# A change to a kernel

A Trainium2 kernel in raw Bass. Each change is traced through the code before it is run; then its result is given, and at the end why.

## The inputs

The reference program's inputs, by name, type and shape:

~~~text
L0_attn_hidden_states: float32 [2, 512, 256]
L0_attn_Wq: float32 [256, 2048]
L0_attn_Wk: float32 [256, 2048]
L0_attn_Wv: float32 [256, 2048]
L0_attn_Wo: float32 [2048, 256]
L0_attn_bo: float32 [256]
L0_ffn_router_w: float32 [256, 8]
L0_ffn_gate_w: float32 [8, 256, 256]
L0_ffn_up_w: float32 [8, 256, 256]
L0_ffn_down_w: float32 [8, 256, 256]
L0_ffn_shared_gate_w: float32 [256, 256]
L0_ffn_shared_up_w: float32 [256, 256]
L0_ffn_shared_down_w: float32 [256, 256]
L1_attn_Wqkv: float32 [256, 384]
L1_attn_bqkv: float32 [384]
L1_attn_Wo: float32 [256, 256]
L1_attn_bo: float32 [256]
L1_ffn_router_w: float32 [256, 8]
L1_ffn_gate_w: float32 [8, 256, 256]
L1_ffn_up_w: float32 [8, 256, 256]
L1_ffn_down_w: float32 [8, 256, 256]
L1_ffn_shared_gate_w: float32 [256, 256]
L1_ffn_shared_up_w: float32 [256, 256]
L1_ffn_shared_down_w: float32 [256, 256]
~~~

## The kernel

This version passes the check below. Parts that the changes do not touch are left out, as marked.

~~~python
from contextlib import ExitStack
import concourse.bass as bass
from concourse import mybir
F32 = mybir.dt.float32
F32R = mybir.dt.float32r
BF16 = mybir.dt.bfloat16
I32 = mybir.dt.int32
U32 = mybir.dt.uint32
ALU = mybir.AluOpType
ACT = mybir.ActivationFunctionType
AX = mybir.AxisListType
P = 128
B, S, D = 2, 512, 256
NT = B * S // P
TB = S // P
KC = D // P
# ... lines 17 to 21 left out
CH = SL // P
# ... lines 23 to 25 left out
NR = NT + E - 1
NSF = 7
NXG = 8
NU = NT + NR
def routed(u):
    return u - NSF if NSF <= u < NSF + NR else None
def shared_tile(u):
    return u if u < NSF else u - NR
NQ, NKV, HD = 32, 8, 8
# ... lines 35 to 42 stand in the diff
def build(nc, a, out):
    ctx = ExitStack()
    with ctx:
        def sem(name):
            return ctx.enter_context(nc.semaphore(name))
        def at(name, shape, dt, where):
            n = 1
            for d in shape[1:]:
                n *= d
            size = n * (2 if dt == BF16 else 4)
            t = nc.alloc_sbuf_tensor_at(name, shape, dt, offset=where[0])
            where[0] += (size + 31) // 32 * 32
            assert where[0] <= LIMIT, (name, where[0], LIMIT, here[0])
            return t
# ... lines 57 to 63 left out
        xn = xn_id[:, :, 0:D]
        in_xT = [here[0]]
        xT = at("xT", [P, KC, B * S], F32, here)
        in_y, l1_in_y = [here[0]], [here[0]]
        y = at("y", [P, NT, D], F32, here)
        ident = at("ident", [P, P], F32, here)
        identb = at("identb", [P, P], BF16, here)
        ones = at("ones", [P, P], F32, here)
# ... lines 72 to 89 left out
        zeros = at("zeros", [P, D], F32, here)
# ... lines 91 to 118 left out
        me = [here[0]]
        w_gu = at("w_gu", [P, E, KC, 2 * F], F32, me)
        in_wd = me[0]
# ... lines 122 to 136 left out
        cnt = at("cnt", [P, E], F32, me)
        cmp = at("cmp", [P, E, E], F32, me)
        tiles_of = at("tiles_of", [P, E], F32, me)
        tiles_end = at("tiles_end", [P, E], F32, me)
        row0 = at("row0", [P, E], F32, me)
        place = at("place", [P, NT, E], F32, me)
        slot_f = at("slot_f", [P, NT], F32, me)
        slot = at("slot", [P, NT], U32, me)
        past = at("past", [P, 16, E], F32, me)
# ... lines 146 to 175 stand in the diff
        routed_y = [nc.dram_tensor(f"routed_y{l}", [NR + B * S, D], F32).ap() for l in range(2)]
        x_loaded = sem("x_loaded")
        small_loaded = sem("small_loaded")
        consts = sem("consts")
        const_casts = sem("const_casts")
        zeroed = sem("zeroed")
        var_ready, rstd_ready = ([sem(f"{n}_{of}") for of in "xy"] for n in ("var_ready", "rstd_ready"))
        dve_chain = sem("dve_chain")
        xn_ready, xT_made, xT_ready = sem("xn_ready"), sem("xT_made"), sem("xT_ready")
        numbered = sem("numbered")
        x_summed = sem("x_summed")
        last_summed = sem("last_summed")
        stored = sem("stored")
        w_loaded = {n: sem(f"w_loaded_{n}") for n in ("k", "q", "v", "o")}
        w_hi_ready, w_lo_ready = ({n: sem(f"w_{p}_{n}") for n in "kq"} for p in ("hi", "lo"))
        split_hi, split_lo, xT_lo_ready = sem("split_hi"), sem("split_lo"), sem("xT_lo_ready")
        product = sem("product")
# ... lines 193 to 197 left out
        out_done = sem("out_done")
        y_ready = sem("y_ready")
        pool_chain = sem("pool_chain")
        def per_layer(name):
            return [sem(f"{name}{l}") for l in range(2)]
# ... lines 203 to 205 left out
        rank_read, logits_read = per_layer("rank_read"), per_layer("logits_read")
        slot_ready, expert_ready = per_layer("slot_ready"), per_layer("expert_ready")
        best_ready, score_ready, scaled = per_layer("best_ready"), per_layer("score_ready"), per_layer("scaled")
        scattered = per_layer("scattered")
        xg_loaded = [[sem(f"xg_loaded{l}_{i}") for i in range(NXG)] for l in range(2)]
        xgT_made, xgT_ready = per_layer("xgT_made"), per_layer("xgT_ready")
        gu_made, silu_ready, h_ready = per_layer("gu_made"), per_layer("silu_ready"), per_layer("h_ready")
        hT_made, hT_ready = per_layer("hT_made"), per_layer("hT_ready")
        d_made, yr_ready = per_layer("d_made"), per_layer("yr_ready")
# ... lines 215 to 224 stand in the diff
        av_done, oT_ready, att_ready = sem("av_done"), sem("oT_ready"), sem("att_ready")
        attT_made, proj_made = sem("attT_made"), sem("proj_made")
        att0_copied, att1_copied = sem("att0_copied"), sem("att1_copied")
# ... lines 228 to 258 left out
        def load(eng, dst, src, s):
            return eng.dma_start(dst, src).then_inc(s, 16)
        def sync_program(sp):
# ... lines 262 to 264 left out
            cols = {n: a[f"L0_attn_W{n}"].rearrange("(c p) n -> p c n", p=P) for n in "kqv"}
            rows = a["L0_attn_Wo"].rearrange("(j p) n -> p j n", p=P)
# ... lines 267 to 312 left out
        def sp_moe(sp, l):
# ... lines 314 to 316 left out
            for e in range(E):
                for i, n in enumerate(("gate", "up")):
                    load(sp, w_gu[:, e, :, i * F:(i + 1) * F], a[f"{pre}{n}_w"][e].rearrange("(c p) f -> p c f", p=P),
                         moe_w[l])
                load(sp, w_d[:, e], a[f"{pre}down_w"][e].rearrange("(c p) f -> p c f", p=P), moe_w[l])
            sp.wait_ge(scattered[l], 16 * NT)
            def fetch(r):
                if r >= NXG:
                    sp.wait_ge(yr_stored[l][(r - NXG) % 4], 16 * ((r - NXG) // 4 + 1))
                load(sp, xg[r % NXG][:], sorted_x[l][r * P:(r + 1) * P, :], xg_loaded[l][r % NXG])
# ... lines 327 to 334 stand in the diff
            rows = routed_y[l][NR:, :].rearrange("(t p) d -> p t d", p=P)
            for t in range(0, NT, 2):
                load(sp, y[:, t:t + 2, :], rows[:, t:t + 2, :], gathered[l][t // 2])
        N_CONSTS = 14
        def gpsimd_program(pool):
            g = nc.gpsimd
            count = [0]
            def link(ins):
                count[0] += 1
                ins.then_inc(pool_chain, 1)
                pool.wait_ge(pool_chain, count[0])
            def weight_lo(n, s):
                full, hi, lo = {"k": (wk_f, wk_hi, wk_lo), "q": (wq_f, wq_hi, wq_lo)}[n]
# ... lines 348 to 350 left out
                g.tensor_tensor(lo[:], full[:], hi[:].bitcast(F32), ALU.subtract).then_inc(w_lo_ready[n], 1)
# ... lines 352 to 365 left out
            for t in range(TB):
                ins = g.affine_select(out=pick[:], in_=pick[:], compare_op=ALU.not_equal, fill=1.0, base=-32 * t,
# ... lines 368 to 393 left out
        def pool_rstd(pool, of, p, half):
            sl = slice(half * TB, (half + 1) * TB)
# ... lines 396 to 399 left out
            pool.wait_ge(rstd_ready[of], 2 * n + 1)
            nc.gpsimd.tensor_tensor(shift[of][:, sl], nmean[of][:, sl], rstd[of][:, sl],
                                    ALU.mult).then_inc(rstd_ready[of], 1)
# ... lines 403 to 416 stand in the diff
                sl = slice(half * TB, (half + 1) * TB)
                pool.wait_ge(split_hi, half + 1)
                g.tensor_tensor(xn_lo[:, sl], xn[:, sl], xn_hi[:, sl].bitcast(F32), ALU.subtract).then_inc(split_lo, 1)
            pool.wait_ge(split_lo, 2)
            for b in range(B):
                for zero in (nk[b], rec_hi[b], rec_lo[b]):
                    g.memset(zero[:].bitcast(F32), 0.0).then_inc(rec_zeroed, 1)
            for s in range(NS):
                for b in range(B):
                    pool.wait_ge(dve_done, dve_through(s, ("K", b, TB - 1)))
                    hi, lo = k_hi[b][:].bitcast(F32), k_lo[b][:].bitcast(F32)
                    if s or b:
                        pool.wait_ge(product, made(s, ("S", 0, 0)) if b else made(s - 1, ("S", 1, 0)))
# ... lines 430 to 440 left out
        def pool_moe(pool, l):
# ... lines 442 to 451 left out
            if l == 0:
                pool_l1(pool)
            for r in range(NR):
# ... lines 455 to 460 stand in the diff
            def link(ins):
                count[0] += 1
                ins.then_inc(dve_chain, 1)
                dve.wait_ge(dve_chain, count[0])
            def mark(ins):
                count[0] += 1
                ins.then_inc(dve_chain, 1)
            def settle():
                dve.wait_ge(dve_chain, count[0])
            dve.wait_ge(consts, 4)
            v.tensor_copy(identb[:], ident[:]).then_inc(const_casts, 1)
# ... lines 472 to 474 left out
            def stats(src, half, make=None, y_before=0):
                of = int(src is y)
                tiles = range(half * TB, (half + 1) * TB)
# ... lines 478 to 492 left out
            def close_x(p, half):
# ... lines 494 to 496 left out
                for t in range(half * TB, (half + 1) * TB):
                    ins = v.scalar_tensor_tensor(x[:, t, :], y[:, t, :], rstd[1][:, t:t + 1], x[:, t, :],
# ... lines 499 to 515 left out
            def turn_lo(i):
                dve.wait_ge(xT_ready, i + 1)
                cols = slice(i * 256, (i + 1) * 256)
# ... lines 519 to 539 left out
        def dve_l0(dve, link, mark, settle):
# ... lines 541 to 544 left out
            for s, n in BY_DVE:
                kind, b, i = n
# ... lines 547 to 580 left out
                elif kind == "KVO":
                    ins = v.tensor_tensor(kvo_lo[b][:, 2 * i:2 * i + 2], pt[:].rearrange("p (j m) -> p j m", j=2),
                                          kvo_hi[b][:, 2 * i:2 * i + 2].bitcast(F32), ALU.subtract)
                else:
                    ins = v.tensor_tensor(q[b][:, i], q[b][:, i], pt[:], ALU.mult)
# ... lines 586 to 591 left out
        def dve_moe(dve, link, l):
# ... lines 593 to 631 left out
            for i in range(NU + 2):
# ... lines 633 to 637 left out
                if i >= 2:
# ... lines 639 to 643 left out
                    dst = y_shared[:, shared_tile(u), :] if r is None else yr[r % 4][:]
# ... lines 645 to 651 left out
        def scalar_program(act):
            def turn(p, i):
                act.wait_ge(xT_made, 4 * p + i + 1)
                cols = slice(i * 256, (i + 1) * 256)
                dst = xT_hi if p == 0 else xT
                nc.scalar.activation(dst[:, :, cols], ps[i if p else 4 + i][:].rearrange("p (c n) -> p c n", c=KC),
                                     ACT.Copy).then_inc(xT_ready, 1)
            def weight_hi(n, s):
                full, hi = {"k": (wk_f, wk_hi), "q": (wq_f, wq_hi)}[n]
# ... lines 661 to 664 left out
                nc.scalar.activation(hi[:], full[:], ACT.Copy).then_inc(w_hi_ready[n], 1)
            def normalise(p):
                for half in range(2):
                    if p == 0 and half == 1:
                        weight_hi("k", 0)
                    act.wait_ge(rstd_ready[0], 2 * (2 * p + half + 1))
# ... lines 671 to 678 stand in the diff
                        act.wait_ge(last_summed, t + 1)
                        act.wait_ge(rstd_ready[1], 2 * (2 * p + t // TB + 1))
                    nc.scalar.activation(x[:, t, :], x[:, t, :], ACT.Identity,
                                         bias=shift[1][:, t:t + 1]).then_inc(x_summed, 1)
            normalise(0)
            weight_hi("q", 0)
            for s, n in PRODUCTS:
                kind, b, i = n
                pt = bank(s, n)
                if (s, n) in BY_ACT:
                    act.wait_ge(product, made(s, n))
                    if kind == "K":
                        if s:
                            act.wait_ge(ksum_ready, (s - 1) * B + b + 1)
                        nc.scalar.activation(k_hi[b][:, i], pt[:], ACT.Relu).then_inc(act_done, 1)
                    elif kind == "G":
                        nc.scalar.activation(kx[:, i], pt[:], ACT.Copy).then_inc(act_done, 1)
                    elif kind == "Q":
                        if s:
                            act.wait_ge(q_lo_ready, ((s - 1) * B + b) * CH + i + 1)
                        nc.scalar.activation(q[b][:, i], pt[:], ACT.Relu).then_inc(act_done, 1)
                    else:
                        nc.scalar.activation(kvo_hi[b][:, 2 * i:2 * i + 2],
                                             pt[:].rearrange("p (j m) -> p j m", j=2), ACT.Copy).then_inc(act_done, 1)
                elif kind == "BC":
                    act.wait_ge(dve_done, dve_through(s, n))
                    nc.scalar.activation(q_hi[b][:, i], q[b][:, i], ACT.Copy).then_inc(q_hi_ready, 1)
                if s + 1 < NS and n == ("K", 1, TB - 1):
                    weight_hi("k", s + 1)
                if s + 1 < NS and n == ("Q", 1, CH - 1):
# ... lines 709 to 729 stand in the diff
            nc.scalar.activation(score[:], best[:], ACT.Sigmoid).then_inc(score_ready[l], 1)
            for i in range(-2, NU + 1):
                if 0 <= i < NU:
                    act.wait_ge(gu_made[l], i + 1)
                    if i >= 2:
                        act.wait_ge(h_ready[l], i - 1)
                    nc.scalar.activation(sg[i % 2][:], ps[2 + i % 2][:, 0:F], ACT.Silu).then_inc(silu_ready[l], 1)
                if 1 <= i:
# ... lines 738 to 741 left out
                    nc.scalar.activation(hT[u % 2][:], ps[4 + u % 2][:, 0:F].rearrange("p (c n) -> p c n", c=FC),
                                         ACT.Copy).then_inc(hT_ready[l], 1)
                r = i + 2 - NSF
                if 0 <= r < NR:
                    act.wait_ge(xgT_made[l], r + 1)
                    if r >= 2:
                        act.wait_ge(gu_made[l], i + 1)
                    nc.scalar.activation(xgT[r % 2][:], ps[r % 2][:, 0:D].rearrange("p (c n) -> p c n", c=KC),
# ... lines 750 to 759 stand in the diff
                            last = nc.tensor.transpose(ps[i if p else 4 + i][:, c * 256 + t % 2 * P:c * 256 + (t % 2 + 1) * P],
                                                       xn[:, t, c * P:(c + 1) * P], ident[:])
                    last.then_inc(xT_made, 1)
# ... lines 763 to 772 stand in the diff
            def out_mm(s, b, t, j):
                o = acc[b][t // 2][:, t % 2 * D:(t % 2 + 1) * D]
                tok = slice(t * P, (t + 1) * P)
                return split_mm(o, (q_hi[b][:, j, tok], q_lo[b][:, j, tok]), (kvo_hi[b][:, j], kvo_lo[b][:, j]),
                                start=(s == 0 and j == 0 and t % 2 == 0), stop=(s == NS - 1 and j == CH - 1),
                                skip_group_check=True)
            for s, n in STREAM:
                kind, b, i = n
                if kind == "OUT":
                    if i % 2 == 0:
                        pe.wait_ge(dve_done, dve_through(s, ("KVO", b, i // 2)))
                    pe.wait_ge(q_lo_ready, (s * B + b) * CH + i + 1)
# ... lines 785 to 832 left out
                elif kind == "N":
                    pe.wait_ge(dve_done, dve_through(s, ("S", b, 0)))
                    pe.wait_ge(act_done, act_through(s, ("Q", b, CH - 1)))
                    for j in range(CH):
                        for t in range(TB):
                            last = mm(pt[t * 32:(t + 1) * 32, 0:P], nk[b][:, j * 32:(j + 1) * 32],
                                      q[b][:, j, t * P:(t + 1) * P], start=(j == 0), stop=(j == CH - 1),
                                      skip_group_check=True)
# ... lines 841 to 850 left out
        def pe_moe(pe, l):
            mm = nc.tensor.matmul
# ... lines 853 to 922 left out
            for i in range(NU + 2):
# ... lines 924 to 927 left out
                if 1 <= i <= NU:
# ... lines 929 to 933 left out
                    experts[r] = pe.value_load(expert[0:1, r:r + 1], min_val=0, max_val=E - 1)
                    turn_rows(r)
# ... lines 936 to 1001 stand in the diff
                            if what[0] != "o":
                                copy_turn(what)
                    if 0 <= d < STEPS:
                        act.wait_ge(s2_made, d * GH + j + 1)
                        nc.scalar.activation(pr[d % 3][:, j], ps[4 + j % 2], ACT.Exp, scale=SCALE).then_inc(exp_ready, 1)
            for t in range(TB, NT):
# ... lines 1008 to 1147 stand in the diff
                    pe.wait_ge(max_read, 2 * STEPS)
                    if t >= 2:
                        pe.wait_ge(att0_copied, t - 1)
                    into = ps[t % 2]
                else:
                    pe.wait_ge(att_ready, NG)
                    into = ps[t]
                for c in range(KC):
                    last = nc.tensor.transpose(into[:, c * P:(c + 1) * P], xn[:, t, c * P:(c + 1) * P], ident[:])
                last.then_inc(attT_made, 1)
            def project(t):
# ... lines 1159 to 1162 left out
                else:
                    pe.wait_ge(att1_copied, t - TB + 1)
                for c in range(KC):
# ... lines 1166 to 1188 stand in the diff
                    project(c - PROJ_AT - 1)
            for t in range(TB, NT):
                turn_att(t)
            for t in range(TB, NT):
# ... lines 1193 to 1232 stand in the diff
                if t == 0 and n >= 2:
                    dve.wait_ge(max_ready, n - 1)
# ... lines 1235 to 1252 stand in the diff
            def copy_att(t):
                dve.wait_ge(attT_made, t + 1)
# ... lines 1255 to 1270 stand in the diff
                    l1_y(c - PROJ_AT - 1)
                if c == PROJ_AT + TB:
                    close_y(2, 0, lambda t: None)
# ... lines 1274 to 1276 left out
        def _(eng):
            sync_program(eng)
        @block.gpsimd
        def _(eng):
            gpsimd_program(eng)
        @block.vector
        def _(eng):
            vector_program(eng)
        @block.scalar
        def _(eng):
            scalar_program(eng)
        @block.tensor
        def _(eng):
# ... lines 1290 to 1309 left out
~~~

## The check

Each version is built for the chip and then run in the instruction-level simulator with its race detector on. The run must end, and the outputs must be finite and agree with the reference within bounds. A version can fail by a data race, a semaphore race, a deadlock, NaN or inf, wrong values, a read of memory that it has not written, or a refusal by the build. The simulator fills memory that was never written with NaN and refuses most reads of bytes that still belong to an earlier tile. The race detector takes semaphore waits and drains, with what follows from them, as order. Queue order serves between TensorE's matmuls and transposes, except in the row-tile case below; on another engine it does not order a compute instruction's write after an earlier compute instruction's read, whatever the distance. It also counts as data races, when nothing orders them, two engines on one PSUM bank and 32-partition quadrant, reads included; two matmuls from different row tiles of one tiling mode into one bank and quadrant; and two Pool instructions in which different Q7 cores both read or both write the same 16 partitions, the cores being counted from each operand's start partition. A wait on an engine's compute instruction covers its earlier compute instructions. Most reads of SBUF or PSUM bytes last written under another tensor's name are refused, padding included.

## Change 1, to the kernel above

~~~diff
--- before.py
+++ after.py
@@ -35,8 +35,10 @@
 GH = NQ // NKV
 QKV = HD * (NQ + 2 * NKV)
 KEND = HD * (NQ + NKV)
-HW = 64
-MAXAT = 6 * HD
+HW = 32
+NKT = B * NKV // GH
+Q_AT, K_AT, LO_AT = (0, 1), (0, 2), (2, 1)
+MAXAT, MAXN = 3 * HD, 3
 VW = 32
 NG = B * NKV
 SCALE = float(1.0 / HD ** 0.5)
@@ -146,30 +148,24 @@
         expert_f = at("expert_f", [P, 16], F32, me)
         expert = at("expert", [P, 16], I32, me)
         l1 = [here[0]]
-        l1_first = [l1[0]]
-        rest0 = [at(f"rest0_{i}", [P, TB, KEND], F32, l1) for i in range(2)]
-        ks0 = at("ks0", [P, TB, NKV, 2, P], BF16, l1)
-        assert l1[0] <= in_wd
-        pr = [at(f"pr{i}", [P, GH, S], F32, l1_first) for i in range(3)]
-        l1[0] = max(l1[0], l1_first[0])
+        pr = [at(f"pr{i}", [P, GH, S], F32, l1) for i in range(3)]
         qkv = at("qkv", [P, NT, QKV], F32, l1)
-        part = [[at(f"part{b}_{i}", [P, TB, KEND], BF16, l1) for i in range(3)] for b in range(B)]
         oT = at("oT", [P, S], F32, l1)
-        kT = [at(f"kT{b}", [P, NKV, 2, S], BF16, l1) for b in range(B)]
-        assert l1[0] >= me[0]
-        qs = [at(f"qs{b}", [P, TB, NQ, HW], BF16, l1) for b in range(B)]
-        ks1 = at("ks1", [P, TB, NKV, 2, P], BF16, l1)
+        kT = [at(f"kT{n}", [P, S], F32R, l1) for n in range(NKT)]
+        l1[0] = max(l1[0], me[0])
+        qs = [at(f"qs{b}", [P, TB, NQ, HW], F32, l1) for b in range(B)]
+        ks = [at(f"ks{b}", [P, TB, NKV, HW], F32, l1) for b in range(B)]
         vals = at("vals", [P, NT, NKV, VW], F32, l1)
-        bqkv = at("bqkv", [P, QKV], F32, l1)
+        bqkv, bqkv_in = (at(n, [P, QKV], F32, l1) for n in ("bqkv", "bqkv_in"))
+        wqkv_in = at("wqkv_in", [P, KC, QKV], F32, l1)
         wqkv = at("wqkv", [P, KC, QKV], F32, l1)
         wo1 = at("wo1", [P, KC, D], F32, l1)
-        rest1 = [at(f"rest1_{i}", [P, TB, KEND], F32, l1) for i in range(2)]
         mx = [at(f"mx{i}", [P, TB, GH], F32, l1) for i in range(2)]
         mr = [at(f"mr{i}", [P, TB, GH], F32, l1) for i in range(2)]
+        mp = at("mp", [P, MAXN, TB * GH], BF16, l1)
         dn = at("dn", [P, TB, GH], F32, l1)
-        rest, ks = [rest0, rest1], [ks0, ks1]
-        qT1 = [at(f"qT1_{i}", [P, 2, S], BF16, l1_in_y) for i in range(2)]
-        qT2 = [at(f"qT2_{i}", [P, 2, S], BF16, l1_in_y) for i in range(2)]
+        qT1 = [at(f"qT1_{i}", [P, S], F32R, l1_in_y) for i in range(2)]
+        qT2 = [at(f"qT2_{i}", [P, S], F32R, l1_in_y) for i in range(2)]
         psum = ctx.enter_context(nc.psum_tensor("psum", [P, 8 * 512], F32))
         ps = [psum[:, i * 512:(i + 1) * 512] for i in range(8)]
         sorted_x = [nc.dram_tensor(f"sorted_x{l}", [NR * P, D + 1], F32).ap() for l in range(2)]
@@ -215,10 +211,10 @@
         yr_stored = [[sem(f"yr_stored{l}_{i}") for i in range(4)] for l in range(2)]
         gathered = [[sem(f"gathered{l}_{t}") for t in range(0, NT, 2)] for l in range(2)]
         qkv_made, qkv_ready, turn_copied = (sem(n) for n in ("qkv_made", "qkv_ready", "turn_copied"))
-        q_stacked, k_stacked = per_layer("q_stacked"), per_layer("k_stacked")
-        ks0_consts, l1_consts = sem("ks0_consts"), sem("l1_consts")
+        k_hi_made, q_hi_made, k_stacked, q_stacked = (per_layer(n) for n in ("k_hi_made", "q_hi_made", "k_stacked", "q_stacked"))
+        l1_consts, l1_ordered = sem("l1_consts"), sem("l1_ordered")
+        vals_ready = sem("vals_ready")
         l1_loaded = sem("l1_loaded")
-        part_ready = [sem(f"part_ready{hh}") for hh in range(2)]
         turned = sem("turned")
         s1_made, max_read, max_ready = sem("s1_made"), sem("max_read"), sem("max_ready")
         s2_made, exp_ready = sem("s2_made"), sem("exp_ready")
@@ -327,8 +323,8 @@
             for r in range(NR):
                 fetch(r)
             if l == 0:
-                load(sp, wqkv[:], a["L1_attn_Wqkv"].rearrange("(c p) n -> p c n", p=P), l1_loaded)
-                load(sp, bqkv[:], a["L1_attn_bqkv"].partition_broadcast(P), l1_loaded)
+                load(sp, wqkv_in[:], a["L1_attn_Wqkv"].rearrange("(c p) n -> p c n", p=P), l1_loaded)
+                load(sp, bqkv_in[:], a["L1_attn_bqkv"].partition_broadcast(P), l1_loaded)
                 load(sp, wo1[:], a["L1_attn_Wo"].rearrange("(c p) n -> p c n", p=P), l1_loaded)
             for i in range(4):
                 sp.wait_ge(yr_stored[l][i], 16 * len([r for r in range(NR) if r % 4 == i]))
@@ -403,14 +399,25 @@
         def pool_l1(pool):
             g = nc.gpsimd
             g.memset(vals[:], 0.0).then_inc(l1_consts, 1)
-            g.memset(ks[1][:].bitcast(F32), 0.0).then_inc(l1_consts, 1)
             for b in range(B):
-                g.memset(qs[b][:, :, :, MAXAT:HW].bitcast(F32), 0.0).then_inc(l1_consts, 1)
-            pool.wait_ge(l1_consts, 4)
-            for ver in range(2):
-                at_ = ver * HW + MAXAT
-                g.memset(ks[1][:, :, :, ver, at_:at_ + 3], 1.0).then_inc(l1_consts, 1)
+                g.memset(ks[b][:, :, :, MAXAT:HW], 0.0).then_inc(l1_consts, 1)
+                g.memset(qs[b][:, :, :, MAXAT:HW], 0.0).then_inc(l1_consts, 1)
+            pool.wait_ge(l1_consts, 5)
+            for b in range(B):
+                g.memset(ks[b][:, :, :, MAXAT:MAXAT + MAXN], 1.0).then_inc(l1_consts, 1)
             g.memset(vals[:, :, :, HD:HD + 1], 1.0).then_inc(l1_consts, 1)
+        L1_CONSTS = 8
+        def order_heads(pool):
+            g = nc.gpsimd
+            pool.wait_ge(l1_loaded, 48)
+            rows = [(wqkv[:, c], wqkv_in[:, c]) for c in range(KC)] + [(bqkv[:], bqkv_in[:])]
+            for to, src in rows:
+                for s_ in range(2):
+                    cols = slice(s_ * NQ // 2 * HD, (s_ + 1) * NQ // 2 * HD)
+                    g.tensor_copy(to[:, cols].rearrange("p (h r d) -> p r h d", r=GH, d=HD),
+                                  src[:, cols].rearrange("p (r h d) -> p r h d", r=GH, d=HD)).then_inc(l1_ordered, 1)
+                g.tensor_copy(to[:, NQ * HD:], src[:, NQ * HD:]).then_inc(l1_ordered, 1)
+        L1_ORDERED = 3 * (KC + 1)
         def pool_l0(pool, link, weight_lo):
             g = nc.gpsimd
             for half in range(2):
@@ -455,6 +462,8 @@
                 pool.wait_ge(yr_ready[l], NSF + r + 1)
                 g.indirect_dma_start(routed_y[l][:, :], bass.IndirectOffsetOnAxis(
                     ap=xg[r % NXG][:, D:D + 1].bitcast(U32), axis=0), yr[r % 4][:], None).then_inc(yr_stored[l][r % 4], 16)
+            if l == 0:
+                order_heads(pool)
         def vector_program(dve):
             v = nc.vector
             count = [0]
@@ -671,8 +680,9 @@
                     for t in range(half * TB, (half + 1) * TB):
                         nc.scalar.activation(xn[:, t, :], x[:, t, :], ACT.Identity, bias=shift[0][:, t:t + 1],
                                              scale=rstd[0][:, t:t + 1]).then_inc(xn_ready, 1)
-                    turn(p, 2 * half)
-                    turn(p, 2 * half + 1)
+                    if p != 2 or half == 0:
+                        turn(p, 2 * half)
+                        turn(p, 2 * half + 1)
             def complete(p):
                 for t in range(NT):
                     if p == BLOCKS - 1:
@@ -709,21 +719,11 @@
                     weight_hi("q", s + 1)
             for p in range(1, BLOCKS):
                 normalise(p)
-                complete(p - 1)
                 if p == 2:
-                    act_l1(act)
+                    act_l1(act, turn, complete)
                 else:
+                    complete(p - 1)
                     act_moe(act, p // 2)
-                if p == 1:
-                    act.wait_ge(gu_made[0], NU)
-                    nc.scalar.activation(ks0[:].bitcast(F32).rearrange("p t g v n -> p (t g v n)").rearrange(
-                        "p (r d) -> p r d", d=D), zeros[:].unsqueeze(1).to_broadcast([P, TB * NKV * P // D, D]),
-                        ACT.Copy).then_inc(ks0_consts, 1)
-                    act.wait_ge(ks0_consts, 1)
-                    for ver in range(2):
-                        at_ = ver * HW + MAXAT
-                        nc.scalar.activation(ks0[:, :, :, ver, at_:at_ + 3], ones[:, 0:TB * NKV * 3].rearrange(
-                            "p (t g i) -> p t g i", t=TB, g=NKV), ACT.Copy).then_inc(ks0_consts, 1)
             complete(BLOCKS - 1)
         def act_moe(act, l):
             act.wait_ge(best_ready[l], 1)
@@ -750,10 +750,10 @@
                                          ACT.Copy).then_inc(xgT_ready[l], 1)
         def tensor_program(pe):
             mm = nc.tensor.matmul
-            def turn_x(p):
+            def turn_x(p, parts=range(4)):
                 if p == 0:
                     pe.wait_ge(consts, 4)
-                for i in range(4):
+                for i in parts:
                     for t in (2 * i, 2 * i + 1):
                         pe.wait_ge(xn_ready, NT * p + t + 1)
                         for c in range(KC):
@@ -763,10 +763,11 @@
             turn_x(0)
             pe_l0(pe)
             for p in range(1, BLOCKS):
-                turn_x(p)
                 if p == 2:
-                    pe_l1(pe)
+                    turn_x(p, range(2))
+                    pe_l1(pe, turn_x)
                 else:
+                    turn_x(p)
                     pe_moe(pe, p // 2)
         def pe_l0(pe):
             mm = nc.tensor.matmul
@@ -936,66 +937,74 @@
                 if i >= 2:
                     down(i - 2)
         STEPS = NG * TB
-        LAG = 7
+        LAG = 6
         PROJ_AT = STEPS + 1
         PROJ_BANK = [ps[2 + t % 2] for t in range(TB)] + ps[TB:NT]
-        QKV_BANK = (4, 5, 6, 0, 1, 2, 3, 4)
-        K1_AT = (11, 15, 19, 23, 27, 31, 35, 39)
+        QKV_BANK = (4, 5, 6, 7, 4, 5, 4, 5)
         def turns_at(c):
-            items = []
-            if c < TB:
-                items.append(("k", 0, TB + c))
-            if c in K1_AT:
-                items.append(("k", 1, K1_AT.index(c)))
-            if c % TB == 0 and c // TB + 1 < NG:
-                items.append(("q1", 0, c // TB + 1))
-            if c % TB == 1 and 0 <= (c - 5) // TB < NG:
-                items.append(("q2", 0, (c - 5) // TB))
-            if c % TB == 2 and 0 <= (c - 14) // TB < NG:
-                items.append(("o", 0, (c - 14) // TB))
-            return items
-        END = STEPS + 12
-        FIRST = [("k", 0, t) for t in range(TB)] + [("q1", 0, 0)]
+            if c % TB == 0:
+                what = ("o", (c - 12) // TB)
+            elif c % TB == 1:
+                what = ("q2", (c - 5) // TB)
+            elif c % TB == 2:
+                what = ("q1", c // TB + 1)
+            else:
+                what = ("k", (c + 5) // 16 if (c + 5) % 16 == 0 else NG)
+            return [what] if 0 <= what[1] < (NKT if what[0] == "k" else NG) else []
+        END = STEPS + LAG + 3
+        FIRST = [("k", 0), ("q1", 0)]
         TURNS = FIRST + [x_ for c_ in range(END) for x_ in turns_at(c_)]
         BY_READER = {"act": [x_ for x_ in TURNS if x_[0] != "o"], "dve": [x_ for x_ in TURNS if x_[0] == "o"]}
         def turn_no(what):
             return TURNS.index(what) + 1
         def turn_bank(n):
-            return ps[(7, 5, 6, 7, 5)[n] if n < len(FIRST) else 7]
-        LAST_IN_BANK = {3: 0, 4: 1, 5: 3}
+            return ps[6] if n == 0 else ps[7]
         def wait_read(eng, what):
             if what[0] == "o":
                 eng.wait_ge(att_ready, BY_READER["dve"].index(what) + 1)
             else:
                 eng.wait_ge(turn_copied, BY_READER["act"].index(what) + 1)
-        def act_l1(act):
+        def heads_of(ap, d=HD):
+            return ap.rearrange("p (h d) -> p h d", d=d)
+        def places(tile, b, t, at_):
+            first, n = at_[0], 2 if at_ != LO_AT else 1
+            step = at_[1] - at_[0] if n == 2 else 1
+            return tile[b][:, t].rearrange("p h (n d) -> p h n d", d=HD)[:, :, first:first + (n - 1) * step + 1:step, :]
+        def stack_hi(b, t, kind):
+            tile, n, at_, first = (qs, NQ, Q_AT, 0) if kind == "q" else (ks, NKV, K_AT, NQ * HD)
+            return nc.scalar.activation(
+                places(tile, b, t, at_).bitcast(F32R),
+                heads_of(qkv[:, b * TB + t, first:first + n * HD]).unsqueeze(2).to_broadcast([P, n, 2, HD]), ACT.Copy)
+        def stack_lo(eng, b, t, kind):
+            tile, n, first, hi, lo = (qs, NQ, 0, 0, 2) if kind == "q" else (ks, NKV, NQ * HD, 0, 1)
+            return eng.tensor_tensor(tile[b][:, t, :, lo * HD:(lo + 1) * HD],
+                                     heads_of(qkv[:, b * TB + t, first:first + n * HD]),
+                                     tile[b][:, t, :, hi * HD:(hi + 1) * HD], ALU.subtract)
+        def act_l1(act, turn_copy, complete):
             def copy_turn(what):
-                kind, b, i = what
+                kind, n = what
                 act.wait_ge(turned, turn_no(what))
-                turned_ = turn_bank(TURNS.index(what)).bitcast(BF16)
-                if kind == "k":
-                    half, t = i // TB, i % TB
-                    dst, src = kT[b][:, half * 4:half * 4 + 4, :, t * P:(t + 1) * P], turned_.rearrange(
-                        "p (g w n) -> p g w n", g=4, w=2)
-                else:
-                    dst, src = (qT1 if kind == "q1" else qT2)[i % 2][:], turned_.rearrange("p (i n) -> p i n", i=2)
-                nc.scalar.activation(dst, src, ACT.Copy).then_inc(turn_copied, 1)
-            def query_stack(hh, i):
-                act.wait_ge(part_ready[hh], i + 1)
-                for t in range(TB):
-                    stack_queries(nc.scalar, 0, t, i, HALVES[hh]).then_inc(q_stacked[0], 1)
-            for i in range(3):
-                query_stack(0, i)
-                copy_turn(FIRST[i])
-            for what in FIRST[3:]:
+                dst = kT[n] if kind == "k" else (qT1 if kind == "q1" else qT2)[n % 2]
+                nc.scalar.activation(dst[:], turn_bank(TURNS.index(what)), ACT.Copy).then_inc(turn_copied, 1)
+            def hi_parts(b, t):
+                act.wait_ge(qkv_ready, b * TB + t + 1)
+                stack_hi(b, t, "k").then_inc(k_hi_made[b], 1)
+                stack_hi(b, t, "q").then_inc(q_hi_made[b], 1)
+            act.wait_ge(l1_consts, L1_CONSTS)
+            for t in range(TB):
+                hi_parts(0, t)
+            for what in FIRST:
                 copy_turn(what)
+            turn_copy(2, 2)
+            turn_copy(2, 3)
             for c in range(END):
                 d = c - LAG
-                if c < 6 and c % 2 == 1:
-                    query_stack(1, c // 2)
-                if 0 <= d < STEPS:
-                    if d >= 3:
-                        act.wait_ge(av_done, d - 2)
+                if 1 <= c <= TB:
+                    hi_parts(1, c - 1)
+                if c == TB:
+                    complete(1)
+                if d >= 3 and d < STEPS:
+                    act.wait_ge(av_done, d - 2)
                 for j in range(GH):
                     if j == 2:
                         for what in turns_at(c):
@@ -1008,140 +1017,114 @@
                 act.wait_ge(attT_made, t + 1)
                 nc.scalar.activation(xT[:, :, t * P:(t + 1) * P],
                                      ps[t][:, 0:D].rearrange("p (c n) -> p c n", c=KC), ACT.Copy).then_inc(att1_copied, 1)
-        HALVES = (slice(0, NQ // 2), slice(NQ // 2, NQ))
-        QUERY_AT = ((0, 3), (3, 2), (5, 1))
-        def stack_queries(eng, b, t, i, heads=slice(0, NQ)):
-            at_, n = QUERY_AT[i]
-            nh = heads.stop - heads.start
-            dst = qs[b][:, t, heads, at_ * HD:(at_ + n) * HD].rearrange("p h (n d) -> p h n d", d=HD)
-            src = part[b][i][:, t, heads.start * HD:heads.stop * HD].rearrange(
-                "p (h d) -> p h d", d=HD).unsqueeze(2).to_broadcast([P, nh, n, HD])
-            if eng is nc.scalar:
-                return eng.activation(dst, src, ACT.Copy)
-            return eng.tensor_copy(dst, src)
-        def stack_keys(eng, b, ver, at_, i):
-            return eng.tensor_copy(ks[b][:, :, :, ver, ver * HW + at_ * HD:ver * HW + (at_ + 1) * HD],
-                                   part[b][i][:, :, NQ * HD:].rearrange("p t (g d) -> p t g d", d=HD))
-        KEY_PARTS = (0, 1, 2, 0, 1, 0)
         def pool_l1_loop(pool, link):
             g = nc.gpsimd
-            b = 1
-            def split(k, tiles, cols):
-                i = k // 2
-                src = qkv[:, b * TB + tiles.start:b * TB + tiles.stop, cols] if i == 0 else rest[b][i - 1][:, tiles, cols]
-                if k % 2 == 0:
-                    link(g.tensor_copy(part[b][i][:, tiles, cols], src))
-                else:
-                    link(g.tensor_tensor(rest[b][i][:, tiles, cols], src, part[b][i][:, tiles, cols], ALU.subtract))
-            SPLIT, STACK = 5, 2 * len(KEY_PARTS)
-            STEPS_OF = (SPLIT, STACK, SPLIT * TB, 3 * TB)
-            def prepare(k):
-                if k < SPLIT:
-                    return split(k, slice(0, TB), slice(NQ * HD, KEND))
-                k -= SPLIT
-                if k < STACK:
-                    ver, at_ = divmod(k, len(KEY_PARTS))
-                    return stack_keys(g, b, ver, at_, KEY_PARTS[at_]).then_inc(k_stacked[b], 1)
-                k -= STACK
-                if k < SPLIT * TB:
-                    t, k = divmod(k, SPLIT)
-                    return split(k, slice(t, t + 1), slice(0, NQ * HD))
-                t, i = divmod(k - SPLIT * TB, 3)
-                return stack_queries(g, b, t, i).then_inc(q_stacked[b], 1)
-            shares = (6, 9, 9, 9, 7, 5, 4)
-            assert sum(shares) == sum(STEPS_OF)
-            pool.wait_ge(qkv_ready, NT)
-            cols = slice(NQ // 2 * HD, NQ * HD)
-            for i in range(3):
-                src = qkv[:, 0:TB, cols] if i == 0 else rest[0][i - 1][:, :, cols]
-                g.tensor_copy(part[0][i][:, :, cols], src).then_inc(part_ready[1], 1)
-                pool.wait_ge(part_ready[1], i + 1)
-                if i < 2:
-                    link(g.tensor_tensor(rest[0][i][:, :, cols], src, part[0][i][:, :, cols], ALU.subtract))
+            pool.wait_ge(l1_consts, L1_CONSTS)
+            for t in range(TB):
+                pool.wait_ge(q_hi_made[0], t + 1)
+                stack_lo(g, 0, t, "q").then_inc(q_stacked[0], 1)
+            def values(b):
+                tiles = slice(b * TB, (b + 1) * TB)
+                g.tensor_copy(vals[:, tiles, :, 0:HD],
+                              qkv[:, tiles, KEND:QKV].rearrange("p t (g d) -> p t g d", d=HD)).then_inc(vals_ready, 1)
+            values(0)
+            def second_batch(t):
+                pool.wait_ge(k_hi_made[1], t + 1)
+                stack_lo(g, 1, t, "k").then_inc(k_stacked[1], 1)
+                pool.wait_ge(q_hi_made[1], t + 1)
+                stack_lo(g, 1, t, "q").then_inc(q_stacked[1], 1)
             for n in range(NG):
-                for k in range(sum(shares[:n]), sum(shares[:n + 1])):
-                    prepare(k)
+                if 1 <= n <= TB:
+                    second_batch(n - 1)
+                if n == TB:
+                    values(1)
                 bb, gg = n // NKV, n % NKV
                 pool.wait_ge(max_read, (n + 1) * TB * 2)
-                to = [qs[bb][:, :, gg * GH:(gg + 1) * GH, MAXAT + i] for i in range(3)]
-                m = mx[n % 2]
-                link(g.tensor_copy(to[0], m[:]))
-                link(g.tensor_tensor(mr[0][:], m[:], to[0], ALU.subtract))
-                link(g.tensor_copy(to[1], mr[0][:]))
-                link(g.tensor_tensor(mr[1][:], mr[0][:], to[1], ALU.subtract))
-                g.tensor_copy(to[2], mr[1][:]).then_inc(max_ready, 1)
-        def pe_l1(pe):
+                m = mx[n % 2][:].rearrange("p t h -> p (t h)")
+                low = [r[:].rearrange("p t h -> p (t h)") for r in mr]
+                link(g.tensor_copy(mp[:, 0], m))
+                link(g.tensor_tensor(low[0], m, mp[:, 0], ALU.subtract))
+                link(g.tensor_copy(mp[:, 1], low[0]))
+                link(g.tensor_tensor(low[1], low[0], mp[:, 1], ALU.subtract))
+                link(g.tensor_copy(mp[:, 2], low[1]))
+                g.tensor_copy(qs[bb][:, :, gg * GH:(gg + 1) * GH, MAXAT:MAXAT + MAXN],
+                              mp[:].rearrange("p i (t h) -> p t h i", h=GH)).then_inc(max_ready, 1)
+        def pe_l1(pe, turn_x):
             mm = nc.tensor.matmul
-            pe.wait_ge(l1_loaded, 48)
-            for t in range(NT):
-                pe.wait_ge(xT_ready, 4 * 2 + (t // 2 + 1 if t < 3 else max(t // 2 + 1, t % 7 - 2 if t < 7 else 4)))
-                if t >= 7:
-                    pe.wait_ge(qkv_ready, t - 6)
+            pe.wait_ge(l1_ordered, L1_ORDERED)
+            def project_qkv(t):
+                pe.wait_ge(xT_ready, 4 * 2 + t // 2 + 1)
+                if t >= TB:
+                    pe.wait_ge(qkv_ready, t - 1 if t >= 6 else TB)
                 for c in range(KC):
                     last = mm(ps[QKV_BANK[t]][:, 0:QKV], xT[:, c, t * P:(t + 1) * P], wqkv[:, c],
                               start=(c == 0), stop=(c == KC - 1))
                 last.then_inc(qkv_made, 1)
             def turn(what):
                 n = TURNS.index(what)
-                if n >= 3:
-                    wait_read(pe, TURNS[LAST_IN_BANK.get(n, n - 1)])
+                if n >= 2:
+                    wait_read(pe, TURNS[n - 1])
+                else:
+                    pe.wait_ge(qkv_ready, TB)
                 into = turn_bank(n)
-                kind, b, i = what
+                kind, i = what
+                b, u = divmod(i, 2 if kind == "k" else NKV)
                 if kind == "o":
                     pe.wait_ge(oT_ready, i + 1)
-                    for t in range(TB):
-                        last = nc.tensor.transpose(into[:, t * P:(t + 1) * P], oT[:, t * P:(t + 1) * P], ident[:])
                 elif kind == "k":
-                    pe.wait_ge(k_stacked[b], 2 * len(KEY_PARTS))
-                    half, t = i // TB, i % TB
-                    for k in range(8):
-                        last = nc.tensor.transpose(into.bitcast(BF16)[:, k * P:(k + 1) * P],
-                                                   ks[b][:, t, half * 4 + k // 2, k % 2, :], identb[:])
+                    pe.wait_ge(k_stacked[b], TB)
                 else:
-                    b, g = i // NKV, i % NKV
-                    pe.wait_ge(q_stacked[b], 3 * TB * (2 if b == 0 and g >= NKV // 2 else 1))
+                    pe.wait_ge(q_stacked[b], TB)
                     if kind == "q2":
                         pe.wait_ge(max_ready, i + 1)
-                    for k in range(2):
-                        for t in range(TB):
-                            last = nc.tensor.transpose(
-                                into.bitcast(BF16)[:, (k * TB + t) * P:(k * TB + t + 1) * P],
-                                qs[b][:, t, GH * g + 2 * k:GH * g + 2 * k + 2, :].rearrange("p h w -> p (h w)"), identb[:])
+                for t in range(TB):
+                    if kind == "o":
+                        src = oT[:, t * P:(t + 1) * P]
+                    elif kind == "k":
+                        src = ks[b][:, t, GH * u:GH * (u + 1), :].rearrange("p h w -> p (h w)")
+                    else:
+                        src = qs[b][:, t, GH * u:GH * (u + 1), :].rearrange("p h w -> p (h w)")
+                    last = nc.tensor.transpose(into[:, t * P:(t + 1) * P], src, ident[:])
                 last.then_inc(turned, 1)
             def scores1(c, i):
                 n, t = c // TB, c % TB
-                b, g = n // NKV, n % NKV
                 if 2 * c + i >= 2:
                     pe.wait_ge(max_read, 2 * c + i - 1)
+                elif i == 1:
+                    pe.wait_ge(xT_ready, 4 * 2 + 4)
                 if t == 0 and i == 0:
-                    wait_read(pe, ("q1", 0, n))
-                    if g in (0, NKV // 2):
-                        wait_read(pe, ("k", b, TB - 1 if g == 0 else 2 * TB - 1))
+                    wait_read(pe, ("q1", n))
+                    wait_read(pe, ("k", n // GH))
                 for ver in range(2):
-                    last = mm(ps[2 * i + ver], qT1[n % 2][:, i, t * P:(t + 1) * P], kT[b][:, g, ver, :],
-                              start=True, stop=True)
+                    rows = slice((2 * i + ver) * HW, (2 * i + ver + 1) * HW)
+                    last = mm(ps[2 * i + ver], qT1[n % 2][rows, t * P:(t + 1) * P], kT[n // GH][rows, :], start=True, stop=True)
                 last.then_inc(s1_made, 1)
             def scores2(d, i):
                 n, kc = d // TB, d % TB
-                b, g = n // NKV, n % NKV
+                if d == 0:
+                    pe.wait_ge(qkv_ready, NT)
                 if kc == 0 and i == 0:
-                    wait_read(pe, ("q2", 0, n))
+                    wait_read(pe, ("q2", n))
                 for ver in range(2):
                     k = d * GH + 2 * i + ver
                     if k >= 2:
                         pe.wait_ge(exp_ready, k - 1)
-                    mm(ps[4 + ver], kT[b][:, g, ver, kc * P:(kc + 1) * P], qT2[n % 2][:, i, :], start=True,
+                    rows = slice((2 * i + ver) * HW, (2 * i + ver + 1) * HW)
+                    mm(ps[4 + ver], kT[n // GH][rows, kc * P:(kc + 1) * P], qT2[n % 2][rows, :], start=True,
                        stop=True).then_inc(s2_made, 1)
-            def weigh(d):
+            def weigh(d, half):
                 n, kc = d // TB, d % TB
-                b, g = n // NKV, n % NKV
                 pe.wait_ge(exp_ready, (d + 1) * GH)
-                if kc == 0 and n:
-                    pe.wait_ge(oT_ready, n)
+                if half == 0 and kc == 0:
+                    pe.wait_ge(vals_ready, n // NKV + 1)
+                    if n:
+                        pe.wait_ge(oT_ready, n)
+                cols = slice(half * S // 2, (half + 1) * S // 2)
                 for j in range(GH):
-                    last = mm(ps[6][j * VW:(j + 1) * VW, :], vals[:, b * TB + kc, g, :], pr[d % 3][:, j],
-                              start=(kc == 0), stop=(kc == TB - 1), skip_group_check=True)
-                last.then_inc(av_done, 1)
+                    last = mm(ps[6][j * VW:(j + 1) * VW, cols], vals[:, n // NKV * TB + kc, n % NKV // GH * GH + j, :], pr[d % 3][:, j, cols],
+                              start=(kc == 0 and half == 0), stop=(kc == TB - 1), skip_group_check=True)
+                if half:
+                    last.then_inc(av_done, 1)
             def turn_att(t):
                 if t < TB:
                     pe.wait_ge(att_ready, NKV)
@@ -1166,23 +1149,31 @@
                     last = mm(PROJ_BANK[t][:, 0:D], xT[:, c, t * P:(t + 1) * P], wo1[:, c],
                               start=(c == 0), stop=(c == KC - 1))
                 last.then_inc(proj_made, 1)
+            for t in range(TB):
+                project_qkv(t)
+            turn_x(2, range(2, 4))
             for what in FIRST:
                 turn(what)
-            pe.wait_ge(qkv_ready, NT)
             for c in range(END):
                 d = c - LAG
                 if c < STEPS:
                     scores1(c, 0)
-                if 0 <= d - 2 < STEPS:
-                    weigh(d - 2)
                 if 0 <= d < STEPS:
                     scores2(d, 0)
+                if 0 <= d - 2 < STEPS and (d - 2) % TB:
+                    weigh(d - 2, 0)
                 for what in turns_at(c):
                     turn(what)
                 if c < STEPS:
                     scores1(c, 1)
                 if 0 <= d < STEPS:
                     scores2(d, 1)
+                if c < TB:
+                    project_qkv(TB + c)
+                if 0 <= d - 2 < STEPS:
+                    if (d - 2) % TB == 0:
+                        weigh(d - 2, 0)
+                    weigh(d - 2, 1)
                 if 0 <= c - PROJ_AT < TB:
                     turn_att(c - PROJ_AT)
                 if 1 <= c - PROJ_AT <= TB:
@@ -1193,40 +1184,19 @@
                 project(t)
         def dve_l1(dve, link, mark, settle, close_y, close_x):
             v = nc.vector
-            dve.wait_ge(l1_loaded, 48)
+            dve.wait_ge(l1_ordered, L1_ORDERED)
+            dve.wait_ge(l1_consts, L1_CONSTS)
             def take(t):
                 dve.wait_ge(qkv_made, t + 1)
                 v.tensor_tensor(qkv[:, t, :], ps[QKV_BANK[t]][:, 0:QKV], bqkv[:], ALU.add).then_inc(qkv_ready, 1)
+            def key_lo(t):
+                dve.wait_ge(k_hi_made[0], t + 1)
+                stack_lo(v, 0, t, "k").then_inc(k_stacked[0], 1)
             for t in range(TB):
                 take(t)
-            dve.wait_ge(qkv_ready, TB)
-            keys = slice(NQ * HD, KEND)
-            src = qkv[:, 0:TB, keys]
-            for i in range(3):
-                link(v.tensor_copy(part[0][i][:, :, keys], src))
-                if i < 2:
-                    link(v.tensor_tensor(rest[0][i][:, :, keys], src, part[0][i][:, :, keys], ALU.subtract))
-                    src = rest[0][i][:, :, keys]
-            dve.wait_ge(l1_consts, 7)
-            dve.wait_ge(ks0_consts, 3)
-            for ver in range(2):
-                for at_, i in enumerate(KEY_PARTS):
-                    stack_keys(v, 0, ver, at_, i).then_inc(k_stacked[0], 1)
-            def query_step(k):
-                i, cols = k // 2, slice(0, NQ // 2 * HD)
-                src = qkv[:, 0:TB, cols] if i == 0 else rest[0][i - 1][:, :, cols]
-                if k % 2 == 0:
-                    v.tensor_copy(part[0][i][:, :, cols], src).then_inc(part_ready[0], 1)
-                    dve.wait_ge(part_ready[0], i + 1)
-                else:
-                    link(v.tensor_tensor(rest[0][i][:, :, cols], src, part[0][i][:, :, cols], ALU.subtract))
-            for k in range(5):
-                query_step(k)
-                if k < NT - TB:
-                    take(TB + k)
-            dve.wait_ge(qkv_ready, NT)
-            mark(v.tensor_copy(vals[:, :, :, 0:HD], qkv[:, :, KEND:QKV].rearrange("p t (g d) -> p t g d", d=HD)))
-            settle()
+                if t:
+                    key_lo(t - 1)
+            key_lo(TB - 1)
             def maximum(c, i):
                 n, t = c // TB, c % TB
                 dve.wait_ge(s1_made, 2 * c + i + 1)
@@ -1235,18 +1205,13 @@
                 v.tensor_reduce(mx[n % 2][:, t, 2 * i:2 * i + 2], psum[:, i * 1024:(i + 1) * 1024].rearrange(
                     "p (h n) -> p h n", h=2), AX.X, ALU.max, negate=True).then_inc(max_read, 1)
             def outputs(n):
-                b, g = n // NKV, n % NKV
-                dve.wait_ge(turned, turn_no(("o", 0, n)))
+                b, half, h_ = n // NKV, n % NKV // GH, n % GH
+                dve.wait_ge(turned, turn_no(("o", n)))
                 o = ps[7].rearrange("p (t h w) -> p t h w", t=TB, h=GH)
                 link(v.reciprocal(dn[:], o[:, :, :, HD]))
-                for t in range(TB):
-                    ins = v.tensor_tensor(
-                        xn[:, b * TB + t, g * GH * HD:(g + 1) * GH * HD].rearrange("p (h d) -> p h d", d=HD),
-                        o[:, t, :, 0:HD], dn[:, t, :].unsqueeze(2).to_broadcast([P, GH, HD]), ALU.mult)
-                    if t < TB - 1:
-                        mark(ins)
-                    else:
-                        ins.then_inc(att_ready, 1)
+                v.tensor_tensor(
+                    xn[:, b * TB:(b + 1) * TB, :].rearrange("p t (s r h d) -> p t s r h d", s=2, r=GH, d=HD)[:, :, half, :, h_, :],
+                    o[:, :, :, 0:HD], dn[:].unsqueeze(3).to_broadcast([P, TB, GH, HD]), ALU.mult).then_inc(att_ready, 1)
             def l1_y(t):
                 dve.wait_ge(proj_made, t + 1)
                 v.tensor_tensor(y[:, t, :], PROJ_BANK[t][:, 0:D], bo1[:], ALU.add).then_inc(y_ready, 1)
@@ -1255,16 +1220,17 @@
                 v.tensor_copy(xT[:, :, t * P:(t + 1) * P],
                               ps[t % 2][:, 0:D].rearrange("p (c n) -> p c n", c=KC)).then_inc(att0_copied, 1)
             for c in range(END):
-                if c < STEPS:
-                    maximum(c, 0)
-                if c % TB == 0 and c >= 12 and (c - 12) // TB < NG:
-                    n = (c - 12) // TB
+                n = (c - 12) // TB if c % TB == 0 and c >= 12 else -1
+                if 0 <= n < NG:
                     dve.wait_ge(av_done, (n + 1) * TB)
                     v.tensor_copy(oT[:], ps[6]).then_inc(oT_ready, 1)
                 if c < STEPS:
+                    maximum(c, 0)
                     maximum(c, 1)
-                if c % TB == 2 and 0 <= (c - 14) // TB < NG:
-                    outputs((c - 14) // TB)
+                if c < TB:
+                    take(TB + c)
+                if 0 <= n < NG:
+                    outputs(n)
                 if 0 <= c - PROJ_AT < TB:
                     copy_att(c - PROJ_AT)
                 if 1 <= c - PROJ_AT <= TB:
~~~

### Trace

1. Hunks in order.
 - Constants: `HW = 32`, four `kT` tiles, `MAXAT = 24`, `MAXN = 3`.
 - SBUF: `part` and `rest` go; `ks`, `qs`, `kT`, `qT1`, `qT2` become 4-byte; `mp`, `wqkv_in`, `bqkv_in` are new.
 - Semaphores: `k_hi_made`, `q_hi_made`, `l1_ordered`, `vals_ready` are new; `ks0_consts` and `part_ready` go.
 - SP loads the `_in` tiles. Pool: new memsets, and `order_heads` permutes the weights.
 - ACT: block 2's second pair of turns and `complete(1)` move into `act_l1`.
 - PE: `turn_x` is split, `QKV_BANK` is new, `LAG` is 6, turns use banks 6 and 7, scores use 32-row tiles, `weigh` is in halves.
 - Pool loop: low parts, values and max columns. DVE: `take`, `key_lo`, a single-op `outputs`.

2. Space. `qs` stays 16384 B per batch. The two `ks` take 8192 B against 16384 for `ks1`. `rest1` frees 10240; `bqkv_in`, `wqkv_in` and `mp` add 1536 + 3072 + 96. `kT` is 4 × 2048. Both chains shrink, and `l1[0] = max(l1[0], me[0])` keeps early-written tiles off the MoE bytes. The four q tiles still fill y's 8192 B. `l1_y(0)` comes at c = 66, after the last `scores1` at c = 63, and tiles 4 to 7 (over `qT2`) follow the loop.

3. Constants. `l1_consts` gets 1 + 4 = 5, then 2 + 1, giving 8 = `L1_CONSTS`. `l1_ordered` gets 3 × 3 = 9 = `L1_ORDERED`. PE dropped its `l1_loaded` wait; is `wo1` still covered? Pool waits for 48 before its first ordered copy, so PE's wait for 9 carries it.

4. Head permutation. Within half s, new position 4h + r holds old head 16s + 4r + h, whose key group is 4s + r. New group n has s = n%8//4, so row tile j needs key 4s + j. `kT[n // GH]` is built from `ks[b][:, t, GH*u:...]` with u = s, and `vals` uses `n % NKV // GH * GH + j`. The output goes to `[:, :, half, :, h_, :]`, which is old head 16s + 4r + h. All agree, so `wo1` needs no reorder.

5. Stack content. q holds hi, hi, lo, max×3, zeros; k holds hi, lo, hi, ones×3, zeros. The sum is hi·hi + hi·lo + lo·hi − max. Columns 0:8, 8:16 and 16:24 are each written, and 24:32 comes from the memsets. Operands reach `kT` and `qT` through ACT writes typed F32R. The three bf16 parts of the max survive that rounding.

6. Start-up. PE: `turn_x(2, range(2))` into banks 0 and 1, then projections 0 to 3 into banks 4 to 7, then the other turns into banks 2 and 3. Turn 0 goes to bank 6 and turn 1 to bank 7, both after `qkv_ready` ≥ 4. ACT: `hi_parts(0, t)`, FIRST, then `turn_copy(2,2)` and `(2,3)`. Is there a cycle? FIRST's turns need `k_stacked[0]` = 4 (DVE, from `k_hi_made`) and `q_stacked[0]` = 4 (Pool), neither of which needs the late turn copies. Projection 4 needs `xT_ready` 11, which ACT gives before its loop. No cycle.

7. Banks 0 to 3. `scores1(0,0)` follows projection 3's wait for `xT_ready` 10, so banks 0 and 1 were read. `scores1(0,1)` waits for 12. Later calls wait for `max_read` 2c+i−1, the maximum on the same pair at c−1.

8. Banks 4 and 5. Projections 4 and 5 wait for `qkv_ready` 4, 6 for 5, 7 for 6: the previous user of the bank each time. `scores2(0,·)` at c = 6 waits for 8. Do row tiles 0 and 64 share bank 4 unsynchronised? Product k waits for `exp_ready` k−1, so exp k−2 has read the previous product; this also holds from 4d+2 to 4d+4. In `scores1` bank and row tile are fixed together.

9. Bank 6. Per the Trainium skill's PSUM page, a starting matmul clears bits over the whole bank in its quadrant, and later ones overwrite clear columns. At kc = 0, half 0 starts over columns 0:256 and half 1 follows without start into cleared columns 256:512. Each j has its own quadrant. Clearing waits for `oT_ready` n; the first use follows the read of turn 0 through `wait_read(("k", 0))`.

10. Turn schedule. k: c = 11, 27, 43 gives tiles 1, 2, 3, needed at c = 16, 32, 48. q1 group n+1 at c = 4n+2; q2 group n at 4n+5, used at 4n+6; o group n at 4n+12, the last at 72 < 73. Each turn waits for its predecessor's reader, so bank 7 is safe. DVE at 4n+12 needs `av_done` 4n+4, given by PE at 4n+11. `pr` slot d%3 is reused after `av_done` d−2.

11. Pool's `mp`. The final copy reads `mp` and only increments `max_ready`; the next group writes `mp[:, 0]` on the same engine, where queue order does not serve. Is it covered? Group n+1's write waits for `max_read` 8(n+2), from c = 4n+7. PE at c = 4n+5 ran `turn(("q2", n))`, which waited for `max_ready` n+1, before issuing that score. The chain passes through DVE back to Pool, so it is ordered. The `mr` reads are linked. `mx` keeps its wait `max_ready` n−1.

12. DVE's `dn`. The next reciprocal follows the earlier read: it waits for a `turned` count, and the turn after o(n) waited for `att_ready` n+1. `oT` is rewritten after `outputs(n)` saw `turned`. Values: batch 0 is copied after `q_hi_made[0]` 4, batch 1 at n = 4; `weigh` waits for `vals_ready`.

13. `complete(1)` at c = 4 reads `shift[1]`. Block 2's y statistics come after c = 66, and later scores2 products wait on ACT exps issued after it, so Pool's rewrite is ordered. The lines holding DVE's `x_summed` waits are left out.

14. Operands: the new patterns have at most three free dimensions, `outputs` has one PSUM input, and Pool touches only SBUF. The row tiles start at 0, 32, 64 and 96. The riskiest access is the rewrite of `mp`, closed by `pe.wait_ge(max_ready, i + 1)`. No fault was found; the forecast is that the version will pass, with the remaining risk in left-out waits and builder rules.

Verdict before the run: it passes the check (chance of passing: 77 in 100).

### Result

The version passed the check. It also gave the right result on a Trainium2 chip.

## Why change 1 passed

A near version failed with a data race:

~~~text
PsumBankConflict: PSUM bank conflict (core 0): PE WRITE(psum) and the earlier Activation READ(psum) both use PSUM bank 2, partitions 0-31, and nothing orders them: the earlier instruction is Activation instruction #251 and engine PE is only synchronized with Activation instructions through #250.
Prior Instruction I-3210 : ACT Activation wait:S[xT_made]>=11 out=[dt.float32@xT_51_set+512:[[2048, 128], [1024, 2], [1, 256]]] in=[dt.float32@psum_set+1024:[[4096, 128], [1, 512]], 0, 1, 0] func=ActivationFunctionType.Copy  update:S[xT_ready]++1
[cut]
~~~

From that version to this one:

~~~diff
--- before.py
+++ after.py
@@ -1091,4 +1091,6 @@
                 if 2 * c + i >= 2:
                     pe.wait_ge(max_read, 2 * c + i - 1)
+                elif i == 1:
+                    pe.wait_ge(xT_ready, 4 * 2 + 4)
                 if t == 0 and i == 0:
                     wait_read(pe, ("q1", n))
~~~

The easiest place to break was `scores1(0, 1)`, the first matmul pair into banks 2 and 3. `turn_x(2, range(2, 4))` now fills those banks after projections 0 to 3, and ACT reads them in `turn_copy(2, 2)` and `turn_copy(2, 3)`, issued after both FIRST copies. The group's `wait_read` calls cover only those FIRST copies, and for c = 0 the test `2 * c + i >= 2` is false. The line that orders the banks is `pe.wait_ge(xT_ready, 4 * 2 + 4)`: 12 counts both late copies.

The near version differs only by lacking that branch. Its message names the ACT copy waiting on `xT_made` ≥ 11, which reads `psum_set+1024`, bank 2, as instruction #251. PE is synchronised only through #250, likely the `q1` copy just before it. The PE writer is not named, but is likely `scores1(0, 1)`. `project_qkv(4)` waits for 11 only after it.

The old kernel was protected by `pe.wait_ge(qkv_ready, NT)` before the loop and by projections that had waited for `xT_ready` up to 12. The rule comes from the message and the check, which count a read and a write on one bank and quadrant. The Trainium skill's PSUM page also says that the chip does not arbitrate such accesses and raises an error. The near version on a chip: not run.

The trace in hindsight. The forecast was right. Step 7 decided it: "`scores1(0,1)` waits for 12" is the line that the near version lacked, and step 6 had the ACT order that makes it necessary. Step 14 named the `mp` rewrite as riskiest; its closure in step 11 recounts correctly (`max_read` 8(n+2) at c = 4n+7, `max_ready` n+1 waited for at c = 4n+5). Step 13 rested partly on left-out lines, namely DVE's `x_summed` waits. The simulator pass settles those doubts for the checker, and the right result on the chip supports the values there.

To carry over. When a transpose or its copy-out is moved past the point where a global wait covered it, list for each PSUM bank the last reader on the other engine and the first new writer. Check the first trip separately where a steady-state wait is guarded by `if 2 * c + i >= 2`.
